# A change to a kernel

A Trainium2 kernel in Tile for eight cores. Each change is traced through the code before it is run; then its result is given, and at the end why.

## The inputs

From the reference program:

~~~python
kernel_name = 'mk_hybrid_d1_jaxref_r8_8b4b0c'
~~~

The reference program's inputs, by name, type and shape, before any split over the cores:

~~~text
L0_attn_a_query: bfloat16 [4, 512, 256]
L0_attn_a_key: bfloat16 [2, 256, 256]
L0_attn_a_value: bfloat16 [2, 256, 256]
L0_attn_a_Wqkv: bfloat16 [768, 256]
L0_attn_a_Wproj: bfloat16 [256, 256]
L0_attn_a_bproj: bfloat16 [256]
L0_attn_b_Wq: bfloat16 [256, 2048]
L0_attn_b_Wk: bfloat16 [256, 2048]
L0_attn_b_Wv: bfloat16 [256, 2048]
L0_attn_b_Wb: bfloat16 [256, 16]
L0_attn_b_bb: bfloat16 [16]
L0_attn_b_Wg: bfloat16 [256, 2048]
L0_attn_b_Wo: bfloat16 [2048, 256]
L0_attn_b_qconv_w: bfloat16 [2048, 4]
L0_attn_b_qconv_b: bfloat16 [2048]
L0_attn_b_kconv_w: bfloat16 [2048, 4]
L0_attn_b_kconv_b: bfloat16 [2048]
L0_attn_b_qn_w: bfloat16 [128]
L0_attn_b_qn_b: bfloat16 [128]
L0_attn_b_kn_w: bfloat16 [128]
L0_attn_b_kn_b: bfloat16 [128]
L0_ffn_w1: bfloat16 [256, 256]
L0_ffn_w3: bfloat16 [256, 256]
L0_ffn_w2: bfloat16 [256, 256]
L0_ffn_wr: bfloat16 [8, 256]
~~~

## The kernel

This version passes the check below. Parts that the changes do not touch are left out, as marked.

~~~python
import numpy as np
import ml_dtypes
from concourse import mybir, bass
from concourse.libnrt import PhysicalAddress, get_dma_mask_from_physical, logical_to_physical_core_id
from concourse.kernels.custom_comms.operand import DstId, remote_transfer
BF = mybir.dt.bfloat16
F32 = mybir.dt.float32
ACT = mybir.ActivationFunctionType
ALU = mybir.AluOpType
AX = mybir.AxisListType
GROUPS = [list(range(8))]
EPS = 1e-5
def input_shard_spec():
    return {
        "L0_attn_b_Wq": (None, "hbm"),
        "L0_attn_b_Wk": (None, "hbm"),
        "L0_attn_b_Wv": (None, "hbm"),
        "L0_attn_b_Wg": (None, "hbm"),
        "L0_attn_b_Wo": ("hbm", None),
        "L0_attn_b_Wb": (None, "hbm"),
        "L0_attn_b_bb": ("hbm",),
        "L0_attn_b_qconv_w": ("hbm", None),
# ... lines 23 to 53 left out
def kernel(tc, ins, outs):
# ... lines 55 to 58 left out
    V, S, G, T = nc.vector, nc.scalar, nc.gpsimd, nc.tensor
    pid = nc.partition_id()
    half = pid % 2
    bq = pid // 2
    def const(arr, name):
        return nc.inline_tensor(np.ascontiguousarray(arr), name=name)
    ident_np = np.eye(128, dtype=np.float32)
    selrow_np = np.zeros((128, 4, 128), np.float32)
    selk_np = np.zeros((128, 4, 128), np.float32)
    msk_np = np.zeros((128, 4), np.float32)
    for h in range(4):
        selrow_np[[h, 4 + h, 8 + h], h, :] = 1.0
        selk_np[h, h, :] = 1.0
        msk_np[4 + h, h] = 1.0
    tri_np = np.triu(np.ones((128, 128), np.float32))
    flag_np = np.zeros((8, 2), np.float32)
    flag_np[0, 0] = 1.0
    flag_np[0:2, 1] = 1.0
# ... lines 77 to 81 left out
    with es:
        cst = es.enter_context(tc.sbuf_pool(name="cst", bufs=1))
        wk = es.enter_context(tc.sbuf_pool(name="wk", bufs=2))
        esa = contextlib.ExitStack()
        pa_ = esa.enter_context(tc.sbuf_pool(name="pa", bufs=1))
        wraw = pa_.tile([96, 2, 256], BF, name="wraw")
        xall = pa_.tile([128, 8, 256], BF, name="xall")
        wqkv_d = ins["L0_attn_a_Wqkv"].rearrange("(j r) d -> j r d", j=4)
        def load_x(b, eng):
            eng.dma_start(out=xall[:, 2 * b:2 * b + 2, :],
                          in_=x[b, bass.ds(half * 256, 256), :].rearrange("(q p) d -> p q d", p=128))
        load_x(0, nc.sync)
        for a in range(2):
            nc.scalar.dma_start(out=wraw[:, a, :], in_=wqkv_d[2 * a:2 * a + 2, bass.ds(bq * 48, 48), :])
        for b in range(1, 4):
            load_x(b, nc.sync)
        ident = cst.tile([128, 128], BF, name="ident")
        G.memset(ident[:], 1.0)
        G.affine_select(out=ident[:], in_=ident[:], pattern=[[1, 128]], compare_op=ALU.is_equal, fill=0.0, base=0, channel_multiplier=-1)
        def load(name, shape, src, dt=BF, eng=None):
            t = cst.tile(shape, dt, name=name)
            (eng or nc.sync).dma_start(out=t[:], in_=src)
            return t
        wsmall = {}
        for nm, key in (("wproj", "L0_attn_a_Wproj"), ("w1", "L0_ffn_w1"), ("w3", "L0_ffn_w3"), ("w2", "L0_ffn_w2")):
            wsmall[nm] = load(nm + "_raw", [128, 2, 256], ins[key].rearrange("(k p) d -> p k d", p=128))
        wr_raw = load("wr_raw", [8, 256], ins["L0_ffn_wr"][:, :])
        cf = load("cf", [128, 260], c_f32[:], F32)
        projm, tri, msk = cf[:, 0:128], cf[:, 128:256], cf[:, 256:260]
        cw = cst.tile([128, 2, 8, 4], BF, name="cw")
        cb = cst.tile([128, 2, 8], BF, name="cb")
        for i, nm in ((1, "k"), (0, "q")):
            nc.sync.dma_start(out=cw[:, i, :, :], in_=ins[f"L0_attn_b_{nm}conv_w"].rearrange("(h p) t -> p h t", p=128))
        nv = cst.tile([128, 4], BF, name="nv")
        for i, nm in enumerate(("qn_w", "qn_b", "kn_w", "kn_b")):
            nc.sync.dma_start(out=nv[:, i:i + 1], in_=ins["L0_attn_b_" + nm][:].unsqueeze(1))
        xown = load("xown", [128, 2, 256], x.rearrange("b s d -> (b s) d")[bass.ds(pid * 256, 256), :].rearrange("(q p) d -> p q d", p=128))
        bproj = load("bproj", [128, 256], ins["L0_attn_a_bproj"][:].unsqueeze(0).broadcast_to([128, 256]))
        flags = load("flags", [128, 2], c_flag[bass.ds(pid, 1), :].broadcast_to([128, 2]), F32)
        bw = {}
        for nm in ("Wg", "Wk", "Wq"):
            bw[nm] = load(nm, [128, 2, 1024], ins["L0_attn_b_" + nm].rearrange("(k p) c -> p k c", p=128))
        for i, nm in ((1, "k"), (0, "q")):
            nc.sync.dma_start(out=cb[:, i, :], in_=ins[f"L0_attn_b_{nm}conv_b"][:].rearrange("(h p) -> p h", p=128),
                              allow_slow_non_contiguous=True)
        wb = load("wb", [128, 2, 8], ins["L0_attn_b_Wb"].rearrange("(k p) h -> p k h", p=128))
        bbr = load("bbr", [128, 8], ins["L0_attn_b_bb"][:].unsqueeze(0).broadcast_to([128, 8]))
        csel = load("csel", [128, 8, 128], c_sel[:])
        selrow, selk = csel[:, 0:4, :], csel[:, 4:8, :]
        bw["Wv"] = load("Wv", [128, 2, 1024], ins["L0_attn_b_Wv"].rearrange("(k p) c -> p k c", p=128))
        wo = load("wo", [128, 8, 256], ins["L0_attn_b_Wo"].rearrange("(h p) o -> p h o", p=128))
        pall1 = cst.tile([128, 8, 16], F32, name="pall1")
        pall2 = cst.tile([128, 8, 16], F32, name="pall2")
        xrows = cst.tile([8, 8, 256], F32, name="xrows")
        xT = cst.tile([128, 2, 2, 256], BF, name="xT")
        recv = cst.tile([128, 2, 512], BF, name="recv")
        kout = cst.tile([128, 8, 512], BF, name="kout")
        kvo = [pa_.tile([128, 2, 392], BF, name=f"kvo{i}") for i in range(2)]
        kvp = [pa_.tile([128, 2, 392], BF, name=f"kvp{i}") for i in range(2)]
        zeros = cst.tile([128, 272], BF, name="zeros")
        V.memset(zeros[:], 0.0)
        neghalf = cst.tile([128, 16], F32, name="neghalf")
        V.memset(neghalf[:], -0.5)
        epst = cst.tile([128, 1], F32, name="epst")
        V.memset(epst[:], EPS)
        onesb = cst.tile([128, 1], BF, name="onesb")
        V.memset(onesb[:], 1.0)
        onesf = cst.tile([128, 128], F32, name="onesf")
        G.memset(onesf[:], 1.0)
        half32 = cst.tile([128, 32], F32, name="half32")
# ... lines 152 to 156 left out
        def layernorm(src, n, dst, pool, tag):
            P = src(0).shape[0]
            st = pool.tile([P, n, 6], F32, name=tag + "_st")
            mv = pool.tile([P, n, 2], F32, name=tag + "_mv")
            rs = pool.tile([P, n, 1], F32, name=tag + "_rs")
            for i in range(n):
                V.bn_stats(out=st[:, i, :], in_=src(i))
                V.bn_aggr(out=mv[:, i, :], in_=st[:, i, :])
            V.tensor_scalar(out=rs[:], in0=mv[:, :, 1:2], scalar1=EPS, scalar2=None, op0=ALU.add)
            G.tensor_tensor(out=rs[:], in0=rs[:], in1=neghalf[:P, 0:n].unsqueeze(2), op=ALU.pow)
            for i in range(n):
                V.tensor_scalar(out=dst(i), in0=src(i), scalar1=mv[:, i, 0:1], scalar2=rs[:, i, :],
                                op0=ALU.subtract, op1=ALU.mult)
        qkt = [pa_.tile([128, 10, 128], BF, name=f"qkt{i}") for i in range(2)]
        for t in qkt:
            G.memset(t[:], 0.0)
        def kv_tile(b, own, n):
            t = (kvo if own else kvp)[b // 2][:, b % 2, :]
            return t[:, 128 * n:128 * n + 128], t[:, 256 + 68 * n:324 + 68 * n].rearrange("p (j e) -> p j e", e=17)
        for b in range(4):
            for n in range(2):
                G.memset(kv_tile(b, True, n)[1][:, :, 16:17], 1.0)
        ctxn = cst.tile([128, 2, 256], BF, name="ctxn")
        ctxT = cst.tile([128, 2, 256], BF, name="ctxT")
        x1 = cst.tile([128, 2, 256], F32, name="x1")
        QM = {}
        wT = {}
        esq = contextlib.ExitStack()
        psa = esq.enter_context(tc.psum_pool(name="psa", bufs=1))
        def tb(shape, dt=F32):
            return psa.tile(list(shape), dt, name="tb", bufs=2)
        esm = contextlib.ExitStack()
        esm.enter_context(tc.manual_schedule(engines={mybir.EngineType.PE, mybir.EngineType.Activation, mybir.EngineType.DVE, mybir.EngineType.Pool}))
        wsum = wk.tile([96, 2, 1], F32, name="wsum")
        V.reduce_sum(out=wsum[:], in_=wraw[:], axis=AX.X)
        V.tensor_scalar(out=wsum[:], in0=wsum[:], scalar1=1.0 / 256, scalar2=None, op0=ALU.mult)
        wcen = pa_.tile([96, 2, 256], BF, name="wcen")
        for a in range(2):
            V.tensor_scalar(out=wcen[:, a, :], in0=wraw[:, a, :], scalar1=wsum[:, a, :], scalar2=None, op0=ALU.subtract)
        pt = tb((128, 2, 192), BF)
        for a in range(2):
            for k in range(2):
                T.transpose(pt[:, k, 96 * a:96 * a + 96], wcen[:, a, 128 * k:128 * k + 128], ident[:96, :96])
        wqkvT = pa_.tile([128, 2, 192], BF, name="wqkvT")
        for c in range(3):
            V.tensor_copy(out=wqkvT[:, :, 64 * c:64 * c + 64].rearrange("p k (j e) -> p k j e", e=16),
                          in_=pt[:].rearrange("p k (j r) -> p k j r", r=48)[:, :, :, 16 * c:16 * c + 16])
        RS, XP = {}, {}
        def prep_x(b):
            pt = tb((128, 2, 2, 128), BF)
            for i in range(2):
                for k in range(2):
                    T.transpose(pt[:, k, i, :], xall[:, 2 * b + i, 128 * k:128 * k + 128], ident[:])
            XP[b] = pt
        def prep_stats(b):
            st = wk.tile([128, 2, 6], F32, name="lna_st")
            mv = wk.tile([128, 2, 2], F32, name="lna_mv")
            rs = wk.tile([128, 2, 1], F32, name="lna_rs")
            for i in range(2):
                V.bn_stats(out=st[:, i, :], in_=xall[:, 2 * b + i, :])
            for i in range(2):
                V.bn_aggr(out=mv[:, i, :], in_=st[:, i, :])
            V.tensor_scalar(out=rs[:], in0=mv[:, :, 1:2], scalar1=EPS, scalar2=None, op0=ALU.add)
            G.tensor_tensor(out=rs[:], in0=rs[:], in1=neghalf[:, 0:2].unsqueeze(2), op=ALU.pow)
            xg = wk.tile([128, 2, 256], BF, name="xg")
            V.tensor_copy(out=xg[:], in_=XP[b][:].rearrange("p k i t -> p k (i t)"))
            RS[b], XP[b] = rs, xg
        def q_blocks(qk, i):
            flat = qk[:].rearrange("p s c -> p (s c)")
            return flat[:, 128 * i:128 * i + 4 * 288].rearrange("p (j f) -> p j f", f=288)[:, :, 0:16]
        def prep_qkv(b):
            xg, qk = XP[b], qkt[b % 2]
            pk = tb((128, 2, 192))
            for i in range(2):
                for k in range(2):
                    T.matmul(pk[:, i, :], xg[:, k, 128 * i:128 * i + 128], wqkvT[:, k, :], start=k == 0, stop=k == 1)
            def src(c):
                return pk[:, :, 64 * c:64 * c + 64].rearrange("p i (j e) -> p i j e", e=16)
            r4 = RS[b][:].unsqueeze(3).broadcast_to([128, 2, 4, 16])
            V.tensor_tensor(out=qk[:, 8:10, :].rearrange("p i (j f) -> p i j f", f=32)[:, :, :, 0:16], in0=src(1), in1=r4, op=ALU.mult)
            for i in range(2):
                V.tensor_tensor(out=q_blocks(qk, i), in0=src(0)[:, i], in1=r4[:, i], op=ALU.mult)
            for i in range(2):
                V.tensor_tensor(out=kv_tile(b, True, i)[1][:, :, 0:16], in0=src(2)[:, i], in1=r4[:, i], op=ALU.mult)
        def prep_t(b):
            qk = qkt[b % 2]
            pt = tb((128, 2, 128), BF)
            for i in range(2):
                T.transpose(pt[:, i, :], qk[:, 8 + i, :], ident[:])
            V.tensor_copy(out=kvo[b // 2][:, b % 2, 0:256], in_=pt[:].rearrange("p i t -> p (i t)"))
            pt = tb((128, 8, 128), BF)
            for i in range(8):
                T.transpose(pt[:, i, :], qk[:, i, :], ident[:])
            QM[b] = pa_.tile([128, 8, 128], BF, name=f"QM{b}")
            V.tensor_copy(out=QM[b][:], in_=pt[:])
        rden = cst.tile([128, 4, 2, 4, 1], F32, name="rden")
        cpb = [psa.tile([128, 2, 2, 4, 17], F32, name=f"cps{i}") for i in range(2)]
        for t in cpb:
            T.matmul(t[:].rearrange("p b q j e -> p (b q j e)"), zeros[:, 0:128], zeros[:], start=True, stop=False, skip_group_check=True)
        CPS = [cpb[b // 2][:, b % 2] for b in range(4)]
        PE = {}
        units = [(b, own, n) for own in (True, False) for b in range(4) for n in range(2)]
        def u_scores(u):
            b, own, n = units[u]
            ps = psa.tile([128, 4, 256], F32, name="sps", bufs=2)
            for jp in range(2):
                T.matmul(ps[:, 2 * jp:2 * jp + 2, :], kv_tile(b, own, n)[0], QM[b][:, 4 * jp:4 * jp + 4, :], start=True, stop=True)
            pe = wk.tile([128, 4, 256], BF, name="pexp", bufs=3)
            S.activation(out=pe[:], in_=ps[:], func=ACT.Exp, scale=0.25)
            PE[u] = pe
        def u_values(u):
            b, own, n = units[u]
            for j in range(4):
                for q in range(2):
                    T.matmul(CPS[b][:, q, j, :], PE[u][:, j, 128 * q:128 * q + 128], kv_tile(b, own, n)[1][:, j, :],
                             start=False, stop=(not own and n == 1), skip_group_check=True)
        def normalise(b, cps):
            V.reciprocal(out=rden[:, b], in_=cps[:, :, :, 16:17])
            V.tensor_tensor(out=ctxn[:, :, 64 * b:64 * b + 64].rearrange("p q (j e) -> p q j e", e=16), in0=cps[:, :, :, 0:16],
                            in1=rden[:, b].broadcast_to([128, 2, 4, 16]), op=ALU.mult)
        def ctx_t(k, alloc):
            pt = alloc((128, 2, 128), BF)
            for q in range(2):
                T.transpose(pt[:, q, :], ctxn[:, q, 128 * k:128 * k + 128], ident[:])
            V.tensor_copy(out=ctxT[:, k, :], in_=pt[:].rearrange("p q t -> p (q t)"))
        def small_weight(nm):
            pt = tb((128, 2, 256), BF)
            for k in range(2):
                for o in range(2):
                    T.transpose(pt[:, k, 128 * o:128 * o + 128], wsmall[nm][:, o, 128 * k:128 * k + 128], ident[:])
            wT[nm] = cst.tile([128, 2, 256], BF, name=nm + "T")
            V.tensor_copy(out=wT[nm][:], in_=pt[:])
        def router_weight():
            pt = tb((128, 2, 8), BF)
            for k in range(2):
                T.transpose(pt[:, k, :], wr_raw[:, 128 * k:128 * k + 128], ident[:8, :8])
            V.tensor_copy(out=wrT[:], in_=pt[:])
        wrT = cst.tile([128, 2, 8], BF, name="wrT")
        cmat = cst.tile([128, 128], BF, name="cmat")
        gm = cst.tile([128, 4, 128], BF, name="gm")
        cbf = cst.tile([128, 2, 8], F32, name="cbf")
        diag = cst.tile([128, 2, 8, 4, 128], BF, name="diag")
        def constants_b():
            cwf = cst.tile([128, 2, 8, 4], F32, name="cwf")
            G.tensor_copy(out=cwf[:], in_=cw[:])
            nvf = cst.tile([128, 4], F32, name="nvf")
            G.tensor_copy(out=nvf[:], in_=nv[:])
            vec = cst.tile([128, 4], F32, name="vec")
            G.tensor_tensor(out=vec[:, 0:1], in0=nvf[:, 0:1], in1=nvf[:, 2:3], op=ALU.mult)
            G.tensor_tensor(out=vec[:, 1:2], in0=nvf[:, 2:3], in1=nvf[:, 1:2], op=ALU.mult)
            G.tensor_tensor(out=vec[:, 2:3], in0=nvf[:, 0:1], in1=nvf[:, 3:4], op=ALU.mult)
            pw = cst.tile([128, 128], F32, name="pw")
            G.tensor_scalar(out=pw[:], in0=projm, scalar1=vec[:, 0:1], scalar2=None, op0=ALU.mult)
            gvb = cst.tile([128, 128], F32, name="gvb")
            G.tensor_copy(out=gvb[:], in_=vec[:, 1:2].broadcast_to([128, 128]))
            bqb = cst.tile([128, 128], F32, name="bqb")
            G.tensor_copy(out=bqb[:], in_=nvf[:, 1:2].broadcast_to([128, 128]))
            pcm = tb((128, 260))
            def m(i):
                if i == 0:
                    T.matmul(pcm[:, 0:128], projm, pw[:], start=True, stop=True)
                elif i == 1:
                    T.matmul(pcm[:, 128:256], gvb[:], projm, start=True, stop=True)
                else:
                    T.matmul(pcm[:, 256:257], projm, vec[:, 2:3], start=True, stop=True)
                    T.matmul(pcm[:, 257:258], bqb[:], nvf[:, 3:4], start=True, stop=True)
            return nvf, cwf, pcm, m
        def constants_c(nvf, pcm):
            cms = cst.tile([128, 258], F32, name="cms")
            V.tensor_copy(out=cms[:], in_=pcm[:, 0:258])
            cadd = cst.tile([128, 2], F32, name="cadd")
            G.tensor_scalar(out=cadd[:], in0=cms[:, 256:258], scalar1=1.0 / 128, scalar2=None, op0=ALU.mult)
            G.tensor_scalar(out=cmat[:], in0=cms[:, 0:128], scalar1=cadd[:, 0:1], scalar2=None, op0=ALU.add)
            for h in range(4):
                G.tensor_scalar(out=gm[:, h, :], in0=cms[:, 128:256], scalar1=cadd[:, 1:2], scalar2=msk[:, h:h + 1],
                                op0=ALU.add, op1=ALU.mult)
            G.tensor_copy(out=cbf[:], in_=cb[:])
        tiles = [(h, i) for h in range(8) for i in (1, 0)]
        def diagonals(c):
            h, i = tiles[c]
            for t in range(4):
                V.tensor_scalar(out=diag[:, i, h, t, :], in0=ident[:], scalar1=cwf[:, i, h, t:t + 1], scalar2=None, op0=ALU.mult)
        xpb = cst.tile([128, 2, 256], F32, name="xpb")
        def send_kv(i, sem):
            p2p(cc, tc, sem,
                lambda r: [(r ^ 1, kvo[i][:].rearrange("p b c -> p (b c)"), kvp[i][:].rearrange("p b c -> p (b c)"), 8)],
                lambda r: None)
        for b in range(2):
            prep_x(b)
            prep_stats(b)
        prep_qkv(0)
        prep_t(0)
        for b in range(4):
            u_scores(2 * b)
            if b < 3:
                prep_qkv(b + 1)
            u_scores(2 * b + 1)
            u_values(2 * b)
            if b < 3:
                prep_t(b + 1)
            if b < 2:
                prep_x(b + 2)
                prep_stats(b + 2)
            if b == 1:
                send_kv(0, s_k0)
            if b == 2:
                send_kv(1, s_k1)
                cc.wait_inc(s_k0, 8, acquire=[kvp[0][:]])
                cc.wait_inc(s_k1, 8, acquire=[kvp[1][:]])
            if b < 3:
                u_values(2 * b + 1)
        for u in range(7, 16):
            if u + 1 < 16:
                u_scores(u + 1)
            if u == 7:
                nvf, cwf, pcm, cmm = constants_b()
            if u == 8:
                small_weight("wproj")
                cmm(0)
            if u == 9:
                small_weight("w1")
                cmm(1)
            if u == 10:
                small_weight("w3")
                cmm(2)
                constants_c(nvf, pcm)
            if u == 11:
                small_weight("w2")
                router_weight()
                V.tensor_tensor(out=xpb[:], in0=xown[:], in1=bproj[:].unsqueeze(1).broadcast_to([128, 2, 256]), op=ALU.add)
            if u == 13:
                ctx_t(0, tb)
            if 10 <= u < 15:
                diagonals(u - 10)
            u_values(u)
            if u >= 9 and u % 2 == 1:
                normalise((u - 8) // 2, CPS[(u - 8) // 2])
        ctx_t(1, tb)
        esq.close()
        esm.close()
        esa.close()
        pb = es.enter_context(tc.sbuf_pool(name="pb", bufs=1, reuse_waits="tile"))
        kx = pb.tile([128, 8, 512], BF, name="ks")
        qx = pb.tile([128, 8, 512], BF, name="qs")
        gx = pb.tile([128, 8, 512], BF, name="gs")
        vx = pb.tile([128, 4, 1024], BF, name="vs")
        ya = [pb.tile([128, 4, 128], BF, name=f"ya{g}") for g in range(2)]
        yb = [pb.tile([128, 4, 128], BF, name=f"yb{g}") for g in range(2)]
        ra = [pb.tile([128, 512], BF, name=f"ra{g}") for g in range(2)]
        rb = [pb.tile([128, 512], BF, name=f"rb{g}") for g in range(2)]
        pre = [pb.tile([128, 516], BF, name=f"pre{i}") for i in range(4)]
# ... lines 408 to 412 left out
        def bank(shape=(128, 512), dt=F32):
            return psb.tile(list(shape), dt, name="bk", bufs=8)
        es.enter_context(tc.manual_schedule(engines={mybir.EngineType.PE, mybir.EngineType.Activation, mybir.EngineType.DVE}))
        dummy = cst.tile([1, 1], F32, name="dummy")
        S.activation(out=dummy[:], in_=rden[0:1, 3, 1, 3, :], func=ACT.Silu)
        for q in range(2):
            po = bank((128, 256))
            for k in range(2):
                T.matmul(po[:], ctxT[:, k, 128 * q:128 * q + 128], wT["wproj"][:, k, :], start=k == 0, stop=k == 1)
            V.tensor_tensor(out=x1[:, q, :], in0=po[:], in1=xpb[:, q, :], op=ALU.add)
        def ln_t(xt, dst, tag):
            xnb = wk.tile([128, 2, 256], BF, name="ffx")
            layernorm(lambda i: xt[:, i, :], 2, lambda i: xnb[:, i, :], wk, tag)
            pt = bank((128, 2, 256), BF)
            for q in range(2):
                for k in range(2):
                    T.transpose(pt[:, k, 128 * q:128 * q + 128], xnb[:, q, 128 * k:128 * k + 128], ident[:])
            V.tensor_copy(out=dst[:], in_=pt[:])
        def ffn(xnT, mid=lambda: None):
            ph = bank((128, 2, 256))
            for o in range(2):
                for k in range(2):
                    T.matmul(ph[:, o, :], wT["w1"][:, k, 128 * o:128 * o + 128], xnT[:, k, :], start=k == 0, stop=k == 1)
            pl = bank((128, 2, 8))
            for q in range(2):
                for k in range(2):
                    T.matmul(pl[:, q, :], xnT[:, k, 128 * q:128 * q + 128], wrT[:, k, :], start=k == 0, stop=k == 1)
            h1 = wk.tile([128, 2, 256], BF, name="h1")
            S.activation(out=h1[:], in_=ph[:], func=ACT.Silu)
            m8 = wk.tile([128, 2, 8], F32, name="m8")
            for q in range(2):
                V.max(out=m8[:, q, :], in_=pl[:, q, :])
            dl = wk.tile([128, 2, 1], F32, name="dl")
            V.tensor_tensor(out=dl[:], in0=m8[:, :, 0:1], in1=m8[:, :, 1:2], op=ALU.subtract)
            th = wk.tile([128, 2, 1], F32, name="th")
            S.activation(out=th[:], in_=dl[:], func=ACT.Tanh, scale=0.5)
            g12 = wk.tile([128, 2, 2], F32, name="g12")
            V.tensor_scalar(out=g12[:, :, 0:1], in0=th[:], scalar1=0.5, scalar2=0.5, op0=ALU.mult, op1=ALU.add)
            V.tensor_scalar(out=g12[:, :, 1:2], in0=th[:], scalar1=-0.5, scalar2=0.5, op0=ALU.mult, op1=ALU.add)
            gk = wk.tile([128, 2, 2, 8], BF, name="gk")
            for q in range(2):
                for k in range(2):
                    V.tensor_scalar(out=gk[:, k, q, :], in0=pl[:, q, :], scalar1=m8[:, q, k:k + 1], scalar2=g12[:, q, k:k + 1],
                                    op0=ALU.is_equal, op1=ALU.mult)
            gt = wk.tile([128, 2, 8], BF, name="gt")
            V.tensor_tensor(out=gt[:], in0=gk[:, 0], in1=gk[:, 1], op=ALU.add)
            h2 = wk.tile([128, 2, 256], BF, name="h2")
            ph2 = bank((128, 2, 256))
            for q in range(2):
                for k in range(2):
                    T.matmul(ph2[:, q, :], h1[:, k, 128 * q:128 * q + 128], wT["w3"][:, k, :], start=k == 0, stop=k == 1)
            S.activation(out=h2[:], in_=ph2[:], func=ACT.Silu)
            mid()
            part = wk.tile([128, 2, 8], F32, name="fpart")
            pp = bank((128, 2, 8))
            for o in range(2):
                for q in range(2):
                    T.matmul(pp[:, o, :], h2[:, q, 128 * o:128 * o + 128], gt[:, q, :], start=q == 0, stop=q == 1)
            V.tensor_copy(out=part[:], in_=pp[:])
            return part
        def ffn_rows(pall):
            tot = wk.tile([128, 16], F32, name="tot")
            V.reduce_sum(out=tot[:], in_=pall[:].rearrange("p r c -> p c r"), axis=AX.X)
            totb = wk.tile([128, 2, 8], BF, name="totb")
            V.tensor_copy(out=totb[:], in_=tot[:].rearrange("p (o e) -> p o e", o=2))
            py = bank((8, 256))
            for k in range(2):
                T.matmul(py[:], totb[:, k, :], wT["w2"][:, k, :], start=k == 0, stop=k == 1)
            return py
        diagonals(5)
        def xmov(k):
            return xT[:, :, k, :]
        def gate(h):
            pg = bank()
            for k in range(2):
                T.matmul(pg[:], bw["Wg"][:, k, 128 * h:128 * h + 128], xmov(k), start=k == 0, stop=k == 1)
            S.activation(out=gx[:, h, :], in_=pg[:], func=ACT.Silu)
        def vproj(n, c):
            pv = bank()
            for k in range(2):
                T.matmul(pv[:], xT[:, n // 2, k, 128 * (n % 2):128 * (n % 2) + 128],
                         bw["Wv"][:, k, 512 * c:512 * c + 512], start=k == 0, stop=k == 1)
            V.tensor_copy(out=vx[:, n, 512 * c:512 * c + 512], in_=pv[:])
# ... lines 496 to 498 left out
        def stage_p(c):
            h, i = tiles[c]
            pp = bank()
            for k in range(2):
                T.matmul(pp[:], bw[wnm[i]][:, k, 128 * h:128 * h + 128], xmov(k), start=k == 0, stop=k == 1)
            V.tensor_copy(out=pre[c % 4][:, 4:516], in_=pp[:])
        xnT1 = cst.tile([128, 2, 256], BF, name="xnT1")
        ln_t(x1, xnT1, "lnf")
        xflat = xnT1[:].rearrange("p k t -> p (k t)")
        p2p(cc, tc, s_xt,
            lambda r: [(r, xflat, xT[:, r % 2, :, :].rearrange("p k t -> p (k t)"), 8),
                       (r ^ 1, xflat, xT[:, r % 2, :, :].rearrange("p k t -> p (k t)"), 8)],
            lambda r: None)
        cc.remote_dma_broadcast_einops(xrows[:], x1[0:8, 0, :], remote_sem=s_xr, repeat="R p f -> S p R f")
        cc.wait_inc(s_xt, 16, acquire=[xT[:]])
# ... lines 514 to 519 left out
        py = ffn_rows(pall1)
        x2r = wk.tile([8, 1, 256], F32, name="x2r")
        V.tensor_tensor(out=x2r[:, 0, :], in0=py[:], in1=xrows[:, 0, :], op=ALU.add)
        xr = wk.tile([8, 1, 256], BF, name="xr")
# ... lines 524 to 528 left out
        pt = bank((128, 2, 8), BF)
        for k in range(2):
            T.transpose(pt[:, k, :], xr[:, 0, 128 * k:128 * k + 128], ident[:8, :8])
        dlt = wk.tile([128, 2, 8], F32, name="dlt")
        V.tensor_tensor(out=dlt[:], in0=pt[:], in1=xT[:, 0, :, 0:8], op=ALU.subtract)
        xfix = wk.tile([128, 2, 8], BF, name="xfix")
# ... lines 535 to 537 left out
        V.tensor_copy(out=xT[:, 0, :, 0:8], in_=xfix[:])
# ... lines 539 to 549 left out
        S.activation(out=gx[:, :, 0:8], in_=pgf[:], func=ACT.Silu)
# ... lines 551 to 554 left out
        stat = psb.tile([128, 4, 8, 2, 2], F32, name="bk", bufs=8)
        def stage_c(c):
            h, i = tiles[c]
            if c + 6 < 16:
                diagonals(c + 6)
            pc = bank()
            for t in range(4):
                T.matmul(pc[:], diag[:, i, h, t, :], pre[c % 4][:, 1 + t:513 + t], start=t == 0, stop=t == 3)
            S.activation(out=dsts[i][:, h, :], in_=pc[:], func=ACT.Silu, bias=cbf[:, i, h:h + 1])
            sq = wk.tile([128, 512], BF, name="sq", bufs=4)
            V.tensor_tensor(out=sq[:], in0=dsts[i][:, h, :], in1=dsts[i][:, h, :], op=ALU.mult)
            sqs[c] = sq
        def stage_s(c):
            h, i = tiles[c]
            for j, t in ((0, dsts[i][:, h, :]), (1, sqs[c][:])):
                for n in range(4):
                    T.matmul(stat[:, n, h, i, j:j + 1], t[:, 128 * n:128 * n + 128], onesb[:], start=True, stop=True)
        mean = pb.tile([128, 4, 8, 2], F32, name="mean")
        var = pb.tile([128, 4, 8, 2], F32, name="var")
        sgm = pb.tile([128, 4, 8, 2], F32, name="sgm")
        lnv = pb.tile([128, 4, 8, 2], F32, name="lnv")
        def variance(g):
            s = slice(4 * g, 4 * g + 4)
            V.tensor_scalar(out=mean[:, :, s], in0=stat[:, :, s, :, 0], scalar1=1.0 / 128, scalar2=None, op0=ALU.mult)
            m2 = wk.tile([128, 4, 4, 2], F32, name="m2")
            V.tensor_tensor(out=m2[:], in0=mean[:, :, s], in1=mean[:, :, s], op=ALU.mult)
            V.scalar_tensor_tensor(out=var[:, :, s], in0=stat[:, :, s, :, 1], scalar=1.0 / 128, in1=m2[:], op0=ALU.mult, op1=ALU.subtract)
            V.tensor_scalar(out=var[:, :, s], in0=var[:, :, s], scalar1=0.0, scalar2=EPS, op0=ALU.max, op1=ALU.add)
        def sigma(g):
            s = slice(4 * g, 4 * g + 4)
            G.tensor_tensor(out=sgm[:, :, s], in0=var[:, :, s], in1=half32[:].rearrange("p (n h i) -> p n h i", n=4, h=4), op=ALU.pow)
        def rows_a(g):
            s = slice(4 * g, 4 * g + 4)
            V.tensor_tensor(out=ya[g][:, :, 0:4], in0=sgm[:, :, s, 1], in1=mean[:, :, s, 1], op=ALU.subtract)
            V.tensor_copy(out=ya[g][:, :, 4:8], in_=sgm[:, :, s, 0])
        def rows_b(g):
            s = slice(4 * g, 4 * g + 4)
            rowt = wk.tile([128, 4, 4], F32, name="rowt")
            V.scalar_tensor_tensor(out=rowt[:], in0=lnv[:, :, s, 0], scalar=-0.5, in1=cum[:, :, s], op0=ALU.mult, op1=ALU.subtract)
            V.tensor_copy(out=yb[g][:, :, 0:4], in_=rowt[:])
            V.scalar_tensor_tensor(out=xcol[:, :, s], in0=lnv[:, :, s, 1], scalar=-0.5, in1=xcol[:, :, s], op0=ALU.mult, op1=ALU.add)
            r1 = wk.tile([128, 4, 4], F32, name="r1")
            V.tensor_tensor(out=r1[:], in0=rowt[:], in1=yb[g][:, :, 0:4], op=ALU.subtract)
            V.tensor_copy(out=yb[g][:, :, 4:8], in_=r1[:])
            V.tensor_tensor(out=yb[g][:, :, 8:12], in0=r1[:], in1=yb[g][:, :, 4:8], op=ALU.subtract)
        def rows_t(y, r):
            pt = bank((128, 512), BF)
            for n in range(4):
                T.transpose(pt[:, 128 * n:128 * n + 128], y[:, n, :], ident[:])
            V.tensor_copy(out=r[:], in_=pt[:])
        def recenter(h):
            pk = bank()
            T.matmul(pk[:], selk[:, h % 4, :], ra[h // 4][:], start=True, stop=True)
            V.tensor_tensor(out=kx[:, h, :], in0=pk[:], in1=kx[:, h, :], op=ALU.add)
        z = pb.tile([128, 4, 8], F32, name="z")
        sp = pb.tile([128, 4, 8], F32, name="sp")
        cum = pb.tile([128, 4, 8], F32, name="cum")
        xcol = pb.tile([128, 4, 8], F32, name="xcol")
        V.tensor_tensor(out=z[:], in0=pz[:], in1=bbr[:].unsqueeze(1).broadcast_to([128, 4, 8]), op=ALU.add)
        S.activation(out=sp[:], in_=z[:], func=ACT.Softplus)
        def cumulate():
            pc = bank((128, 7, 8))
            T.matmul(pc[:, 0:4, :], tri, sp[:], start=True, stop=True)
            T.matmul(pc[:, 4:7, :], onesf[:], sp[:, 0:3, :], start=True, stop=True)
            V.tensor_copy(out=cum[:], in_=pc[:, 0:4, :])
            for m in range(3):
                V.tensor_tensor(out=cum[:, m + 1:4, :], in0=cum[:, m + 1:4, :],
                                in1=pc[:, 4 + m:5 + m, :].broadcast_to([128, 3 - m, 8]), op=ALU.add)
            V.tensor_tensor(out=xcol[:], in0=cum[:], in1=z[:], op=ALU.add)
            V.tensor_tensor(out=xcol[:], in0=xcol[:], in1=sp[:], op=ALU.subtract)
        for c in range(18):
# ... lines 626 to 630 left out
                stage_s(c - 2)
            if c == 3:
                cumulate()
            if c == 4:
                yfl = wk.tile([8, 256], F32, name="yfl")
                V.tensor_scalar(out=yfl[:], in0=py[:], scalar1=flags[0:8, 0:1], scalar2=None, op0=ALU.mult)
                V.tensor_tensor(out=x1[0:8, 0, :], in0=x1[0:8, 0, :], in1=yfl[:], op=ALU.add)
            if c == 9:
# ... lines 639 to 644 left out
            if c == 15:
                S.activation(out=lnv[:, :, 0:4], in_=var[:, :, 0:4], func=ACT.Ln)
                rows_b(0)
            if c >= 14:
                vproj(c - 14, 0)
        variance(1)
        S.activation(out=lnv[:, :, 4:8], in_=var[:, :, 4:8], func=ACT.Ln)
        rows_t(yb[0], rb[0])
        recenter(0)
        vproj(0, 1)
        vproj(1, 1)
        OFF = (0, 512, 1024, 896)
        SEG = ((0, 512), (512, 1024), (1024, 1280))
        dts, qts, mts, ogs = {}, {}, {}, {}
        def decay(h):
            pr = bank()
            T.matmul(pr[:], selrow[:, h % 4, :], rb[h // 4][:], start=True, stop=True)
            dt = wk.tile([128, 1280], BF, name="dt", bufs=3)
            for i in range(4):
                S.activation(out=dt[:, OFF[i]:OFF[i] + 512 - 128 * i], in_=pr[:, 128 * i:512], func=ACT.Exp, bias=xcol[:, i, h:h + 1])
            for base in (0, 896):
                step = 512 if base == 0 else 128
                dv = dt[:, base:base + 2 * step].rearrange("p (b c) -> p b c", b=2)[:, :, 0:128]
                G.affine_select(out=dv, in_=dv, pattern=[[0, 2], [1, 128]], compare_op=ALU.is_ge, fill=0.0, base=0, channel_multiplier=-1)
            dts[h] = dt
        def query(h):
            pq = bank()
            T.matmul(pq[:], cmat[:], qx[:, h, :], start=True, stop=False)
            T.matmul(pq[:], gm[:, h % 4, :], ra[h // 4][:], start=False, stop=True)
            qt = wk.tile([128, 512], BF, name="qt")
            S.copy(out=qt[:], in_=pq[:])
            qts[h] = qt
        def scores(h):
            pas = [bank(), bank(), bank((128, 256))]
            for i in range(4):
                b, o = OFF[i] // 512, OFF[i] % 512
                T.matmul(pas[b][:, o:o + 512 - 128 * i], kx[:, h, 128 * i:128 * i + 128], qts[h][:, 128 * i:512],
                         start=True, stop=True, skip_group_check=True)
            mt = wk.tile([128, 1280], BF, name="mt")
            for b, (lo, hi) in enumerate(SEG):
                V.tensor_tensor(out=mt[:, lo:hi], in0=pas[b][:], in1=dts[h][:, lo:hi], op=ALU.mult)
            mts[h] = mt
        def values(h):
            po = bank()
            for i in range(4):
                T.matmul(po[:, 128 * i:512], vx[:, i, 128 * h:128 * h + 128], mts[h][:, OFF[i]:OFF[i] + 512 - 128 * i],
                         start=i == 0, stop=i == 3, skip_group_check=True)
            og = wk.tile([128, 512], BF, name="og")
            V.tensor_tensor(out=og[:], in0=po[:], in1=gx[:, h, :], op=ALU.mult)
            ogs[h] = og
# ... lines 695 to 700 left out
        pso = [psb.tile([128, 2, 256], F32, name="bk", bufs=8) for i in range(2)]
        def project(h):
            for n in range(4):
                T.matmul(pso[n // 2][:, n % 2, :], ogs[h][:, 128 * n:128 * n + 128], wo[:, h, :],
                         start=h == 0 and n % 2 == 0, stop=h == 7, skip_group_check=True)
# ... lines 706 to 722 left out
        S.activation(out=dummy[:], in_=ogs[7][0:1, 0:1], func=ACT.Silu)
        project(7)
        attb = pb.tile([128, 2, 512], BF, name="attb")
        V.tensor_copy(out=attb[:, 0, :], in_=pso[0][:].rearrange("p q o -> p (q o)"))
        S.copy(out=attb[:, 1, :], in_=pso[1][:].rearrange("p q o -> p (q o)"))
# ... lines 728 to 731 left out
        x3 = cst.tile([128, 2, 256], F32, name="x3")
        V.tensor_tensor(out=x3[:].rearrange("p q o -> p (q o)"), in0=recv[:, 0, :], in1=recv[:, 1, :], op=ALU.add)
        V.tensor_tensor(out=x3[:], in0=x3[:], in1=x1[:], op=ALU.add)
        x3b = cst.tile([128, 512], BF, name="x3b")
        S.copy(out=x3b[:], in_=x3[:].rearrange("p q o -> p (q o)"))
        xnT2 = cst.tile([128, 2, 256], BF, name="xnT2")
# ... lines 738 to 748 left out
        py = ffn_rows(pall2)
        orow = wk.tile([8, 256], BF, name="orow")
        V.tensor_tensor(out=orow[:], in0=py[:], in1=x3[0:8, 0, :], op=ALU.add)
        nc.sync.dma_start(out=out[0, 0:8, :], in_=orow[:])
~~~

## The check

Each version is built for the chip and then run in the instruction-level simulator with its race detector on. The run must end, and the outputs must be finite and agree with the reference within bounds. A version can fail by a data race, a semaphore race, a deadlock, NaN or inf, wrong values, a read of memory that it has not written, or a refusal by the build. The simulator fills memory that was never written with NaN and refuses most reads of bytes that still belong to an earlier tile. Tile gives a tile its slot at its first write; tiles of one tag take their slots in the order in which the code first writes them, while other ready work may be reordered; a deadlock over slots is found when the kernel is built.

## Change 1, to the kernel above

~~~diff
--- before.py
+++ after.py
@@ -90,11 +90,10 @@
         def load_x(b, eng):
             eng.dma_start(out=xall[:, 2 * b:2 * b + 2, :],
                           in_=x[b, bass.ds(half * 256, 256), :].rearrange("(q p) d -> p q d", p=128))
-        load_x(0, nc.sync)
-        for a in range(2):
-            nc.scalar.dma_start(out=wraw[:, a, :], in_=wqkv_d[2 * a:2 * a + 2, bass.ds(bq * 48, 48), :])
-        for b in range(1, 4):
-            load_x(b, nc.sync)
+        for a, eng in ((0, nc.scalar), (1, nc.sync)):
+            eng.dma_start(out=wraw[:, a, :], in_=wqkv_d[2 * a:2 * a + 2, bass.ds(bq * 48, 48), :])
+        for b in range(4):
+            load_x(b, nc.scalar if b % 2 == 0 else nc.sync)
         ident = cst.tile([128, 128], BF, name="ident")
         G.memset(ident[:], 1.0)
         G.affine_select(out=ident[:], in_=ident[:], pattern=[[1, 128]], compare_op=ALU.is_equal, fill=0.0, base=0, channel_multiplier=-1)
@@ -167,9 +166,13 @@
             for i in range(n):
                 V.tensor_scalar(out=dst(i), in0=src(i), scalar1=mv[:, i, 0:1], scalar2=rs[:, i, :],
                                 op0=ALU.subtract, op1=ALU.mult)
-        qkt = [pa_.tile([128, 10, 128], BF, name=f"qkt{i}") for i in range(2)]
+        qkt = [pa_.tile([128, 4, 128], BF, name=f"qkt{i}") for i in range(2)]
         for t in qkt:
             G.memset(t[:], 0.0)
+        hmask = cst.tile([128, 4], F32, name="hmask")
+        G.memset(hmask[:], 0.0)
+        for j in range(4):
+            G.memset(hmask[32 * j:32 * j + 32, j:j + 1], 1.0)
         def kv_tile(b, own, n):
             t = (kvo if own else kvp)[b // 2][:, b % 2, :]
             return t[:, 128 * n:128 * n + 128], t[:, 256 + 68 * n:324 + 68 * n].rearrange("p (j e) -> p j e", e=17)
@@ -187,6 +190,13 @@
             return psa.tile(list(shape), dt, name="tb", bufs=2)
         esm = contextlib.ExitStack()
         esm.enter_context(tc.manual_schedule(engines={mybir.EngineType.PE, mybir.EngineType.Activation, mybir.EngineType.DVE, mybir.EngineType.Pool}))
+        rden = cst.tile([128, 4, 2, 4, 1], F32, name="rden")
+        cpb = [psa.tile([128, 2, 2, 4, 17], F32, name=f"cps{i}") for i in range(2)]
+        def clear(n):
+            for i in range(n):
+                T.matmul(cpb[i % 2][:].rearrange("p b q j e -> p (b q j e)"), zeros[:, 0:128], zeros[:], start=True, stop=False,
+                         skip_group_check=True)
+        clear(22)
         wsum = wk.tile([96, 2, 1], F32, name="wsum")
         V.reduce_sum(out=wsum[:], in_=wraw[:], axis=AX.X)
         V.tensor_scalar(out=wsum[:], in0=wsum[:], scalar1=1.0 / 256, scalar2=None, op0=ALU.mult)
@@ -221,38 +231,32 @@
             xg = wk.tile([128, 2, 256], BF, name="xg")
             V.tensor_copy(out=xg[:], in_=XP[b][:].rearrange("p k i t -> p k (i t)"))
             RS[b], XP[b] = rs, xg
-        def q_blocks(qk, i):
-            flat = qk[:].rearrange("p s c -> p (s c)")
-            return flat[:, 128 * i:128 * i + 4 * 288].rearrange("p (j f) -> p j f", f=288)[:, :, 0:16]
         def prep_qkv(b):
             xg, qk = XP[b], qkt[b % 2]
             pk = tb((128, 2, 192))
             for i in range(2):
                 for k in range(2):
                     T.matmul(pk[:, i, :], xg[:, k, 128 * i:128 * i + 128], wqkvT[:, k, :], start=k == 0, stop=k == 1)
+            r4 = RS[b][:].unsqueeze(3).broadcast_to([128, 2, 4, 16])
             def src(c):
                 return pk[:, :, 64 * c:64 * c + 64].rearrange("p i (j e) -> p i j e", e=16)
-            r4 = RS[b][:].unsqueeze(3).broadcast_to([128, 2, 4, 16])
-            V.tensor_tensor(out=qk[:, 8:10, :].rearrange("p i (j f) -> p i j f", f=32)[:, :, :, 0:16], in0=src(1), in1=r4, op=ALU.mult)
-            for i in range(2):
-                V.tensor_tensor(out=q_blocks(qk, i), in0=src(0)[:, i], in1=r4[:, i], op=ALU.mult)
+            for c in range(2):
+                V.tensor_tensor(out=qk[:, 2 * c:2 * c + 2, :].rearrange("p i (j f) -> p i j f", f=32)[:, :, :, 0:16],
+                                in0=src(c), in1=r4, op=ALU.mult)
             for i in range(2):
                 V.tensor_tensor(out=kv_tile(b, True, i)[1][:, :, 0:16], in0=src(2)[:, i], in1=r4[:, i], op=ALU.mult)
         def prep_t(b):
-            qk = qkt[b % 2]
-            pt = tb((128, 2, 128), BF)
-            for i in range(2):
-                T.transpose(pt[:, i, :], qk[:, 8 + i, :], ident[:])
-            V.tensor_copy(out=kvo[b // 2][:, b % 2, 0:256], in_=pt[:].rearrange("p i t -> p (i t)"))
-            pt = tb((128, 8, 128), BF)
-            for i in range(8):
-                T.transpose(pt[:, i, :], qk[:, i, :], ident[:])
-            QM[b] = pa_.tile([128, 8, 128], BF, name=f"QM{b}")
-            V.tensor_copy(out=QM[b][:], in_=pt[:])
-        rden = cst.tile([128, 4, 2, 4, 1], F32, name="rden")
-        cpb = [psa.tile([128, 2, 2, 4, 17], F32, name=f"cps{i}") for i in range(2)]
-        for t in cpb:
-            T.matmul(t[:].rearrange("p b q j e -> p (b q j e)"), zeros[:, 0:128], zeros[:], start=True, stop=False, skip_group_check=True)
+            pt = tb((128, 4, 128), BF)
+            for i in range(4):
+                T.transpose(pt[:, i, :], qkt[b % 2][:, i, :], ident[:])
+            V.tensor_copy(out=kvo[b // 2][:, b % 2, 0:256], in_=pt[:, 2:4, :].rearrange("p i t -> p (i t)"))
+            QM[b] = pa_.tile([128, 4, 256], BF, name=f"QM{b}")
+            for j in range(4):
+                if j < 2:
+                    V.tensor_scalar(out=QM[b][:, j, :], in0=pt[:, 0:2, :].rearrange("p i t -> p (i t)"), scalar1=hmask[:, j:j + 1],
+                                    scalar2=None, op0=ALU.mult)
+                else:
+                    S.activation(out=QM[b][:, j, :], in_=pt[:, 0:2, :].rearrange("p i t -> p (i t)"), func=ACT.Copy, scale=hmask[:, j:j + 1])
         CPS = [cpb[b // 2][:, b % 2] for b in range(4)]
         PE = {}
         units = [(b, own, n) for own in (True, False) for b in range(4) for n in range(2)]
@@ -260,7 +264,7 @@
             b, own, n = units[u]
             ps = psa.tile([128, 4, 256], F32, name="sps", bufs=2)
             for jp in range(2):
-                T.matmul(ps[:, 2 * jp:2 * jp + 2, :], kv_tile(b, own, n)[0], QM[b][:, 4 * jp:4 * jp + 4, :], start=True, stop=True)
+                T.matmul(ps[:, 2 * jp:2 * jp + 2, :], kv_tile(b, own, n)[0], QM[b][:, 2 * jp:2 * jp + 2, :], start=True, stop=True)
             pe = wk.tile([128, 4, 256], BF, name="pexp", bufs=3)
             S.activation(out=pe[:], in_=ps[:], func=ACT.Exp, scale=0.25)
             PE[u] = pe
@@ -279,26 +283,24 @@
             for q in range(2):
                 T.transpose(pt[:, q, :], ctxn[:, q, 128 * k:128 * k + 128], ident[:])
             V.tensor_copy(out=ctxT[:, k, :], in_=pt[:].rearrange("p q t -> p (q t)"))
-        def small_weight(nm):
-            pt = tb((128, 2, 256), BF)
+        def small_weight(nm, alloc, copy):
+            pt = alloc((128, 2, 256), BF)
             for k in range(2):
                 for o in range(2):
                     T.transpose(pt[:, k, 128 * o:128 * o + 128], wsmall[nm][:, o, 128 * k:128 * k + 128], ident[:])
             wT[nm] = cst.tile([128, 2, 256], BF, name=nm + "T")
-            V.tensor_copy(out=wT[nm][:], in_=pt[:])
-        def router_weight():
-            pt = tb((128, 2, 8), BF)
+            copy(out=wT[nm][:], in_=pt[:])
+        def router_weight(alloc, copy):
+            pt = alloc((128, 2, 8), BF)
             for k in range(2):
                 T.transpose(pt[:, k, :], wr_raw[:, 128 * k:128 * k + 128], ident[:8, :8])
-            V.tensor_copy(out=wrT[:], in_=pt[:])
+            copy(out=wrT[:], in_=pt[:])
         wrT = cst.tile([128, 2, 8], BF, name="wrT")
         cmat = cst.tile([128, 128], BF, name="cmat")
         gm = cst.tile([128, 4, 128], BF, name="gm")
         cbf = cst.tile([128, 2, 8], F32, name="cbf")
         diag = cst.tile([128, 2, 8, 4, 128], BF, name="diag")
-        def constants_b():
-            cwf = cst.tile([128, 2, 8, 4], F32, name="cwf")
-            G.tensor_copy(out=cwf[:], in_=cw[:])
+        def constants_b(alloc):
             nvf = cst.tile([128, 4], F32, name="nvf")
             G.tensor_copy(out=nvf[:], in_=nv[:])
             vec = cst.tile([128, 4], F32, name="vec")
@@ -311,7 +313,7 @@
             G.tensor_copy(out=gvb[:], in_=vec[:, 1:2].broadcast_to([128, 128]))
             bqb = cst.tile([128, 128], F32, name="bqb")
             G.tensor_copy(out=bqb[:], in_=nvf[:, 1:2].broadcast_to([128, 128]))
-            pcm = tb((128, 260))
+            pcm = alloc((128, 260))
             def m(i):
                 if i == 0:
                     T.matmul(pcm[:, 0:128], projm, pw[:], start=True, stop=True)
@@ -320,10 +322,10 @@
                 else:
                     T.matmul(pcm[:, 256:257], projm, vec[:, 2:3], start=True, stop=True)
                     T.matmul(pcm[:, 257:258], bqb[:], nvf[:, 3:4], start=True, stop=True)
-            return nvf, cwf, pcm, m
+            return nvf, pcm, m
         def constants_c(nvf, pcm):
             cms = cst.tile([128, 258], F32, name="cms")
-            V.tensor_copy(out=cms[:], in_=pcm[:, 0:258])
+            S.copy(out=cms[:], in_=pcm[:, 0:258])
             cadd = cst.tile([128, 2], F32, name="cadd")
             G.tensor_scalar(out=cadd[:], in0=cms[:, 256:258], scalar1=1.0 / 128, scalar2=None, op0=ALU.mult)
             G.tensor_scalar(out=cmat[:], in0=cms[:, 0:128], scalar1=cadd[:, 0:1], scalar2=None, op0=ALU.add)
@@ -344,23 +346,29 @@
         for b in range(2):
             prep_x(b)
             prep_stats(b)
+        clear(4)
         prep_qkv(0)
+        clear(4)
         prep_t(0)
+        prep_qkv(1)
+        clear(4)
         for b in range(4):
             u_scores(2 * b)
             if b < 3:
-                prep_qkv(b + 1)
+                if b < 2:
+                    prep_x(b + 2)
+                prep_t(b + 1)
             u_scores(2 * b + 1)
             u_values(2 * b)
-            if b < 3:
-                prep_t(b + 1)
             if b < 2:
-                prep_x(b + 2)
                 prep_stats(b + 2)
+                prep_qkv(b + 2)
             if b == 1:
                 send_kv(0, s_k0)
             if b == 2:
                 send_kv(1, s_k1)
+                cwf = cst.tile([128, 2, 8, 4], F32, name="cwf")
+                G.tensor_copy(out=cwf[:], in_=cw[:])
                 cc.wait_inc(s_k0, 8, acquire=[kvp[0][:]])
                 cc.wait_inc(s_k1, 8, acquire=[kvp[1][:]])
             if b < 3:
@@ -368,29 +376,17 @@
         for u in range(7, 16):
             if u + 1 < 16:
                 u_scores(u + 1)
-            if u == 7:
-                nvf, cwf, pcm, cmm = constants_b()
+            u_values(u)
+            if u >= 9 and u % 2 == 1:
+                normalise((u - 8) // 2, CPS[(u - 8) // 2])
             if u == 8:
-                small_weight("wproj")
-                cmm(0)
+                small_weight("wproj", tb, V.tensor_copy)
             if u == 9:
-                small_weight("w1")
-                cmm(1)
-            if u == 10:
-                small_weight("w3")
-                cmm(2)
-                constants_c(nvf, pcm)
-            if u == 11:
-                small_weight("w2")
-                router_weight()
                 V.tensor_tensor(out=xpb[:], in0=xown[:], in1=bproj[:].unsqueeze(1).broadcast_to([128, 2, 256]), op=ALU.add)
             if u == 13:
                 ctx_t(0, tb)
-            if 10 <= u < 15:
-                diagonals(u - 10)
-            u_values(u)
-            if u >= 9 and u % 2 == 1:
-                normalise((u - 8) // 2, CPS[(u - 8) // 2])
+            if 9 <= u < 15:
+                diagonals(u - 9)
         ctx_t(1, tb)
         esq.close()
         esm.close()
@@ -420,6 +416,10 @@
             for k in range(2):
                 T.matmul(po[:], ctxT[:, k, 128 * q:128 * q + 128], wT["wproj"][:, k, :], start=k == 0, stop=k == 1)
             V.tensor_tensor(out=x1[:, q, :], in0=po[:], in1=xpb[:, q, :], op=ALU.add)
+        small_weight("w1", bank, S.copy)
+        small_weight("w3", bank, S.copy)
+        router_weight(bank, S.copy)
+        small_weight("w2", bank, S.copy)
         def ln_t(xt, dst, tag):
             xnb = wk.tile([128, 2, 256], BF, name="ffx")
             layernorm(lambda i: xt[:, i, :], 2, lambda i: xnb[:, i, :], wk, tag)
@@ -479,7 +479,6 @@
             for k in range(2):
                 T.matmul(py[:], totb[:, k, :], wT["w2"][:, k, :], start=k == 0, stop=k == 1)
             return py
-        diagonals(5)
         def xmov(k):
             return xT[:, :, k, :]
         def gate(h):
@@ -631,6 +630,11 @@
                 stage_s(c - 2)
             if c == 3:
                 cumulate()
+                nvf, pcm, cmm = constants_b(bank)
+            if 4 <= c < 7:
+                cmm(c - 4)
+            if c == 7:
+                constants_c(nvf, pcm)
             if c == 4:
                 yfl = wk.tile([8, 256], F32, name="yfl")
                 V.tensor_scalar(out=yfl[:], in0=py[:], scalar1=flags[0:8, 0:1], scalar2=None, op0=ALU.mult)
~~~

### Trace

1. The diff in order.
 - Loads: `wraw` halves and the four `load_x` pieces are spread over the scalar and sync queues.
 - `qkt` shrinks from 10 to 4 slots of 128. A new `hmask` [128,4] F32 in `cst` is filled by Pool.
 - `rden`, `cpb` and the zeroing matmuls move up as `clear(n)`, called with 22, 4, 4 and 4.
 - `prep_qkv` and `prep_t` use the 4-slot layout. `QM[b]` becomes [128,4,256], written by V and S through `hmask`.
 - `u_scores` indexes `QM[b][:, 2*jp:2*jp+2, :]`.
 - `small_weight`, `router_weight` and `constants_b` take an allocator. The first two also take a copy function.
 - `cwf` leaves `constants_b` for `b == 2`. `constants_c` copies with `S.copy`.
 - The prologue and the b loop are reordered. In the u loop, values and `normalise` come first.
 - `w1`, `w3`, `w2` and the router move after `x1`, with tag `bk`. `diagonals` runs 0 to 5 in the u loop.
 - `constants_b(bank)` goes to c == 3, `cmm` to c = 4, 5, 6, `constants_c` to c == 7.

2. Loads. The slices `xall[:, 2*b:2*b+2, :]` and `wraw[:, a, :]` still cover b = 0..3 and a = 0..1 once each, and the destinations are disjoint. Tile supplies the waits for their readers, so the queue choice does not carry correctness.

3. Does the mask reproduce the old `QM`? The old `q_blocks` put block j of half i at flat column 128i + 288j, which is slot 2j+i, column 32j. After the transpose only rows 32j..32j+15 of that slot were non-zero. The new slots 0 and 1 hold all four heads at columns 32j; the gap columns keep the zeros of `G.memset(t[:], 0.0)`. After the transpose, `hmask` column j keeps rows 32j..32j+31. For j = 0 and j = 3 this gives rows 0..15 and 96..111, as before. In `u_scores`, jp = 0 takes heads 0 and 1, 2×256 = 512 columns, which is one bank. The K part is `pt[:, 2:4, :]`, written as slots 2 and 3 by c = 1. The values match.

4. Operand legality. Pool writes only SBUF in `hmask`, at starts 0, 32, 64 and 96. V reads one PSUM tensor plus an SBUF scalar, both starting at partition 0. S reads PSUM and writes BF to SBUF with a [128,1] scale, which the Trainium skill allows for an activation. `hmask` is fully written before manual scheduling opens.

5. `clear`. Each call writes all 2·2·4·17 = 272 columns, and `zeros` has 272. All four calls precede `u_values(0)` on PE in the code. A start matmul rewrites zeros and leaves those columns' bits set; `u_values` with `start=False` then adds. No clear follows any accumulation, so no partial sum is lost.

6. Can tag `tb` (two slots) deadlock? In write order: weights #0, `prep_x(0)` #1, `prep_x(1)` #2, `prep_qkv(0)` #3, `prep_t(0)` #4, `prep_qkv(1)` #5. At b = 0: `prep_x(2)` #6, `prep_t(1)` #7, `prep_qkv(2)` #8. Tile #6 needs #4, whose V and S readers are already issued. Tile #8 needs a slot of #6 or #7: #7 is read in `prep_t(1)`, #6 by `prep_stats(2)` just before. At b = 1: #9 needs a slot of #6, #7 or #8, #10 needs #8, and #11 needs a slot of #9 or #10: #10 is read in `prep_t(2)`, #9 by `prep_stats(3)`. At b = 2: #12 needs a slot of #9, #10 or #11. Every needed reader stands earlier. The banks are 2 for `tb`, 4 for `sps`, 2 for `cps`: eight.

7. Reuse of `qkt` and the sends. `prep_qkv(2)` writes `qkt[0]` after `prep_t(0)`, and `prep_qkv(3)` writes `qkt[1]` after `prep_t(1)`. At b == 1 `kvo[0]` has both batches. At b == 2 `prep_t(3)` precedes `send_kv(1)`. The `rs` and `xg` slots rotate behind the matching `prep_qkv`. The inside of `p2p` is left out, but its calls are unchanged.

8. The u loop. `normalise` runs at u = 9, 11, 13, 15 for b = 0..3, after `u_values(u)` with n = 1. `ctx_t(0)` at u = 13 needs b = 0, 1, done at 9 and 11. `ctx_t(1)` follows u = 15. `diagonals(0..5)` reads `cwf`, written at b == 2, and `stage_c` continues from index 6, so removing `diagonals(5)` leaves no gap.

9. Moved weights. `wT["wproj"]` is made at u == 8, before its use in `po`. `w1`, `w3`, the router and `w2` are written before `ffn` is called. `pcm` holds one of eight `bk` banks from c = 4 to c = 7, beside `stat`, and `py` until c = 4. The other printed banks of the c loop are read promptly, so no slot cycle shows.

10. Is everything that `constants_c` writes ready for its first reader at the new place? It writes `cmat`, `gm` and, in its unchanged last line, `G.tensor_copy(out=cbf[:], in_=cb[:])`. `cmat` and `gm` are read by `query`, defined after the c loop, so they are in time.

11. `cbf` has an earlier reader: `S.activation(out=dsts[i][:, h, :], in_=pc[:], func=ACT.Silu, bias=cbf[:, i, h:h + 1])` in `stage_c`. The exact `stage_c` call in the c loop is left out, but `stage_s(c - 2)` is printed and reads `sqs[c-2]`, which only `stage_c(c-2)` is seen to set. The first trip of `stage_s`, c = 2, therefore needs `stage_c(0)` already issued with bias `cbf[:, 1, 0:1]`. By c = 7 `stage_s(5)` needs `stage_c(0..5)`, all before the printed `if c == 7`.

12. Could another line fill `cbf` first? Its definition is a bare `cst.tile`, and the only printed write is in `constants_c`. The old call at u == 10 preceded the c loop. The diff moved `cwf`'s copy out separately but left `cbf`'s behind. Tile tracks a read against earlier writes; the later Pool write becomes one that must follow the read, and it cannot supply the value.

13. Weighing. The layout, slots and accumulation hold. The bias column of the first convolution stage is read while `cbf` has had no write, on every schedule. The forecast is a refused or flagged read of never-written memory; NaN in the Silu output is the alternative way the same fault could show.

Verdict before the run: it reads memory that it has not written, or goes out of bounds (chance of passing: 3 in 100).

### Result

The version read memory that it had not written, or went out of bounds.

~~~text
concourse.bass_interp.WorkerFailure: Worker process crashed during simulation: 1 (exit code 1), 2 (exit code 1), 3 (exit code 1), 4 (exit code 1), 5 (exit code 1), 6 (exit code 1), 7 (exit code 1), 8 (exit code 1)
Worker 1 raised RuntimeError: Attempt to read data for sbuf tensor cbf_260 (id: 58) accessed memory that's uninitialized
(The other workers' errors are in this exception's `raised`, and on stderr.)
~~~

## Trying a fix

Steps 11 and 12 found this fault. The message's `cbf_260` (id: 58) is the bias tile `cbf`; `constants_c`, its only printed writer, now runs at `c == 7`. The copy needs only `cb`, so it belongs beside `cwf`'s at `b == 2`.

~~~diff
--- before.py
+++ after.py
@@ -333,5 +333,4 @@
                 G.tensor_scalar(out=gm[:, h, :], in0=cms[:, 128:256], scalar1=cadd[:, 1:2], scalar2=msk[:, h:h + 1],
                                 op0=ALU.add, op1=ALU.mult)
-            G.tensor_copy(out=cbf[:], in_=cb[:])
         tiles = [(h, i) for h in range(8) for i in (1, 0)]
         def diagonals(c):
@@ -370,4 +369,5 @@
                 cwf = cst.tile([128, 2, 8, 4], F32, name="cwf")
                 G.tensor_copy(out=cwf[:], in_=cw[:])
+                G.tensor_copy(out=cbf[:], in_=cb[:])
                 cc.wait_inc(s_k0, 8, acquire=[kvp[0][:]])
                 cc.wait_inc(s_k1, 8, acquire=[kvp[1][:]])
~~~

At `b == 2` both `cb` loads are already traced, and all 16 bias columns are written before any `stage_c`. No tile is added. `cmat` and `gm` stay at `c == 7`, before `query` is defined. The remaining risk is a fault that the stop hid, in left-out lines of the `c` loop. None shows in the printed order, so a pass is likely. Chance of passing: 88 in 100.

The patched version passed the check.

The run confirms that the refused read is gone and that the check finds no further fault; the patched version was not run on a chip. The patch cures the fault: the bias values are written before their readers. It gives up no part of the change, beyond putting one more small Pool copy at `b == 2`. The printed code shows no other place to mend. The two hunks were run only together.

## Why change 1 failed

The deciding rule comes from the code's order: Tile makes a read wait for writes already traced, and a write traced later can only be made to follow the read. Before the change, the call of `constants_c` at `u == 10` stood ahead of the whole c loop and protected the bias.

A chip would be harmed: by the code the first activations would take as bias whatever bytes lay in SBUF, giving wrong k and q values (not run).

The trace in hindsight. Steps 11 and 12 decided it, and both hold: the first names the `stage_c` bias as an earlier reader than `c == 7`, the second shows that no other printed line fills `cbf`. Step 11 infers the calls of `stage_c` from `stage_s(c - 2)`, since those lines are left out; the message confirms only that `cbf` was read unwritten. Step 9 leans partly on unseen lines for the `bk` slots.

Recounted: 272 columns in each `clear`, eight PSUM banks, the `tb` sequence to #12, and 512 columns per scores matmul all hold. Step 1 is loose here: `u_scores(u + 1)` still opens the u loop, and values and `normalise` only come ahead of the weights, the `xpb` add, `ctx_t` and `diagonals`.

The message settles step 13's alternative: a refused read, not NaN. The patched version keeps the mask, the `tb` order, the clears and the moved weights, and it passed, which agrees with what steps 3 to 9 conclude about them.

To carry over. When a helper that fills several constants is moved later, list every tile it writes and find the first reader of each; one unrelated copy at its end may be needed much earlier than the rest.
